# A change to a kernel

A Trainium2 kernel in Tile. Each change is traced through the code before it is run; then its result is given, and at the end why.

## The kernel

This version passes the check below. Parts that the changes do not touch are left out, as marked.

~~~python
import math
from contextlib import ExitStack
import numpy as np
import concourse.bass as bass
import concourse.tile as tile
from concourse import mybir
from concourse.masks import make_identity
from concourse._compat import with_exitstack
F32 = mybir.dt.float32
I32 = mybir.dt.int32
AF = mybir.ActivationFunctionType
ALU = mybir.AluOpType
AX = mybir.AxisListType
PSUM = bass.MemoryType.PSUM
P = 128
D = 256
H = 16
HD = 16
PW = 32
NE = 64
TOPK = 6
CAP = 96
F = 128
SF = 512
LN_EPS = 1e-5
LAMBDA_INIT = 0.8 - 0.6 * math.exp(-0.3 * 0)
LOW = -1.0e30
LOWER = -3.0e38
XPW = D + NE
@with_exitstack
def tile_decoder_layer(
    ctx: ExitStack,
    tc: tile.TileContext,
    x: bass.AP,
    cond: bass.AP,
    cos_t: bass.AP,
    sin_t: bass.AP,
    qkv_w: bass.AP,
    qkv_b: bass.AP,
    out_w: bass.AP,
    out_b: bass.AP,
    xin_wT: bass.AP,
    xin_b: bass.AP,
    xout_wT: bass.AP,
    xout_b: bass.AP,
    lams: list,
    router_wT: bass.AP,
    expert_b: bass.AP,
    w1: bass.AP,
    w2: bass.AP,
    sw1T: bass.AP,
    sw2T: bass.AP,
    out: bass.AP,
):
    nc = tc.nc
    B, T, _ = x.shape
    S = cond.shape[1]
    NI = T // P
    NT = B * T
    assert T == 2 * P and S <= P
# ... lines 61 to 67 stand in the diff
        k, m = src.shape
        t = pool.tile([P, k // P, m], F32, name=name)
        nc.sync.dma_start(out=t, in_=src.rearrange("(c p) m -> p c m", p=P))
        return t
    def row(src, name):
        n = src.shape[0]
        t = const.tile([P, n], F32, name=name)
        nc.scalar.dma_start(out=t, in_=src.unsqueeze(0).to_broadcast([P, n]))
        return t
    w_qkv = weights(qkv_w, "w_qkv")
    b_qk = row(qkv_b[: 2 * D], "b_qk")
    cosr = const.tile([P, NI, HD], F32, name="cosr")
    sinr = const.tile([P, NI, HD], F32, name="sinr")
    nc.scalar.dma_start(out=cosr, in_=cos_t.rearrange("(i p) d -> p i d", p=P))
    nc.scalar.dma_start(out=sinr, in_=sin_t.rearrange("(i p) d -> p i d", p=P))
    w_out = weights(out_w, "w_out")
    b_out = row(out_b, "b_out")
    w_xin = weights(xin_wT, "w_xin")
    b_xqk = row(xin_b[: 2 * D], "b_xqk")
# ... lines 87 to 92 stand in the diff
    nc.scalar.dma_start(out=bv[:, 1, :], in_=xin_b[2 * D :].rearrange("(c p) -> p c", p=P))
    mhalf = const.tile([P, 4], F32, name="mhalf")
    nc.gpsimd.memset(mhalf, -0.5)
    rank_i = const.tile([P, NT // P], I32, name="rank_i")
    nc.gpsimd.iota(rank_i, pattern=[[-P, NT // P]], base=NT, channel_multiplier=-1)
    rank = const.tile([P, NT // P], F32, name="rank")
    nc.vector.tensor_copy(rank, rank_i)
    slot_i = const.tile([P, 1], I32, name="slot_i")
# ... lines 101 to 110 stand in the diff
    lam_p = const.tile([P, 2, HD // 2], F32, name="lam_p")
    lam_q = lam_v.rearrange("p (a b) d -> p a b d", b=2)
    nc.vector.tensor_mul(lam_p, lam_q[:, :, 0, :], lam_q[:, :, 1, :])
    lam_s = const.tile([P, 2], F32, name="lam_s")
    nc.vector.tensor_reduce(lam_s, lam_p, AX.X, ALU.add)
    lam_e = const.tile([P, 2], F32, name="lam_e")
    nc.scalar.activation(lam_e, lam_s, AF.Exp)
    lam = const.tile([P, 1], F32, name="lam")
    nc.vector.tensor_sub(lam, lam_e[:, 0:1], lam_e[:, 1:2])
    nc.vector.tensor_scalar(lam, lam, LAMBDA_INIT, 1.0 - LAMBDA_INIT, ALU.add, ALU.mult)
# ... lines 121 to 127 stand in the diff
                nc.tensor.matmul(
                    ps,
                    lhsT=bv[:, n, c : c + 1].to_broadcast([P, P]),
                    rhs=w[:, c, :],
                    start=(c == 0),
                    stop=(c == D // P - 1),
                )
# ... lines 135 to 185 stand in the diff
            out = []
            for i in range(n):
                t = pads.tile(shape, F32, name=f"{name}{i}")
                nc.gpsimd.memset(t, 0.0)
                for view in ones:
                    nc.vector.memset(view(t), 1.0)
                out.append(t)
            return out
        c0, c1 = slice(HD, HD + 1), slice(HD + 1, HD + 2)
# ... lines 195 to 200 left out
        pad_xv = padded([P, H, PW], "pad_xv", 2, [lambda t: t[:, :, c0]])
        all_vals = []
        for i in range(2):
            t = pads.tile([P, NI, NE + 8], F32, name=f"vals{i}")
# ... lines 205 to 212 stand in the diff
            def __init__(self, b):
                self.b = b
                self.qk, self.v, self.xq, self.xk, self.xv, self.vals = (
                    p[b % len(p)] for p in (pad_qk, pad_v, pad_xq, pad_xk, pad_xv, all_vals)
                )
                self.ps = {}
                self.t = {}
                self.m1, self.e1, self.m2, self.e2 = 0, 10, 40, 50
# ... lines 221 to 228 stand in the diff
                    (-12, "pre", self.rotate, 0),
                    (-11, "mm", self.project_qk, 1),
                    (-10, "pre", self.rotate, 1),
# ... lines 232 to 256 left out
                    (22, "mm", self.transpose, "aT", lambda: self.at),
# ... lines 258 to 260 left out
                    (26, "post", self.stats, 1),
                    (27, "post", self.normalise, 1),
# ... lines 263 to 295 left out
                    (64, "mm", self.transpose, "bT", lambda: self.at),
                    (65, "pre", self.moved, "bT"),
                    (65, "mm", self.project, "bT", "o", w_xout),
                    (66, "pre", self.residual_2),
                    (66, "post", self.stats, 2),
# ... lines 301 to 306 stand in the diff
                    (76, "post", self.route, 1),
                    (78, "post", self.route, 2),
                    (80, "post", self.route, 3),
                    (81, "post", self.route, 4),
# ... lines 311 to 316 stand in the diff
                for i in range(NI):
                    for c in range(D // P):
                        pe.transpose(
                            ps[:, c, i * P : (i + 1) * P], src[:, i, c * P : (c + 1) * P], ident
                        )
            def moved(self, key):
                t = self.t[key] = wk.tile([P, D // P, T], F32, tag="T2", name="T2", bufs=3)
                act.copy(t, self.ps.pop(key))
            def heads(self, key, gg, pad):
                ps = self.ps[key, gg] = bank().rearrange("p (g t) -> p g t", g=2)
                for g in range(2):
                    for i in range(NI):
                        h0 = 4 * (2 * gg + g)
                        pe.transpose(
                            ps[:, g, i * P : (i + 1) * P],
                            pad(i)[:, h0 : h0 + 4, :].rearrange("p h w -> p (h w)"),
                            ident,
                        )
            def heads_moved(self, key, gg):
                tag = "kT" if key == "kT" else "qT"
                t = self.t[key, gg] = wk.tile(
                    [P, 2, T], F32, tag=tag, name=tag, bufs=4 if tag == "kT" else 8
                )
                act.copy(t, self.ps.pop((key, gg)))
            def project(self, key, to, w):
                srcT = self.t.pop(key)
                ps = self.ps[to] = bank().rearrange("p (i m) -> p i m", i=NI)
# ... lines 344 to 352 left out
            def stats(self, n):
                r = self.x1 if n == 1 else self.xpt
                st = small.tile([P, NI, 6], F32, tag="st", name="st")
                self.mv = small.tile([P, NI, 2], F32, tag="mv", name="mv")
                for i in range(NI):
                    dve.bn_stats(st[:, i, :], r[:, i, :D])
                    dve.bn_aggr(self.mv[:, i, :], st[:, i, :])
                rs = small.tile([P, NI], F32, tag="rs", name="rs")
                pool.tensor_scalar(rs, self.mv[:, :, 1], LN_EPS, None, ALU.add)
                self.rstd = small.tile([P, NI], F32, tag="rstd", name="rstd")
                pool.tensor_tensor(self.rstd, rs, mhalf[:, :NI], ALU.pow)
            def normalise(self, n):
                r = self.x1 if n == 1 else self.xpt
                for i in range(NI):
                    dve.tensor_scalar(
                        r[:, i, :D],
                        r[:, i, :D],
                        self.mv[:, i, 0:1],
                        self.rstd[:, i : i + 1],
                        ALU.subtract,
# ... lines 373 to 379 stand in the diff
                for c in range(D // P):
                    pe.matmul(
                        ps,
# ... lines 383 to 389 left out
            def rotate(self, i):
                if i == 0:
                    pool.memset(self.qk[:, :, 0, :, c0], 0.0)
                qkb = wk.tile([P, 2 * H, HD], F32, tag="qkb", name="qkb")
                dve.tensor_add(
                    qkb.rearrange("p a d -> p (a d)"), self.ps.pop(("qk", i)), b_qk
                )
                rc = wk.tile([P, 2 * H, HD], F32, tag="rc", name="rc", bufs=1)
                pool.tensor_mul(rc, qkb, cosr[:, i : i + 1, :].to_broadcast([P, 2 * H, HD]))
                pool.tensor_mul(qkb, qkb, sinr[:, i : i + 1, :].to_broadcast([P, 2 * H, HD]))
                c2 = rc.rearrange("p a (d two) -> p a two d", two=2)
                s2 = qkb.rearrange("p a (d two) -> p a two d", two=2)
# ... lines 402 to 404 left out
            def bias_x(self):
                pool.tensor_add(self.xt, self.xt, both(b_out))
            def put_v(self):
                act.copy(
                    self.v[:, :, :, :HD].rearrange("p i h d -> p (i h) d"),
                    self.ps.pop("v").rearrange("p i (h d) -> p (i h) d", h=H),
                )
            def cond_transpose(self):
                ct = wk.tile([S, D], F32, tag="ct", name="ct")
                nc.sync.dma_start(out=ct, in_=cond[self.b])
                ps = self.ps["c"] = bank().rearrange("p (c t) -> p c t", c=2)
                for c in range(D // P):
                    pe.transpose(ps[:, c, :S], ct[:, c * P : (c + 1) * P], ident[:S, :S])
            def cond_moved(self):
                t = self.t["c"] = wk.tile([P, D // P, S], F32, tag="cT", name="cT", bufs=1)
                act.copy(t, self.ps.pop("c")[:, :, :S])
            def cond_project(self):
                kv = self.ps["kv"] = bank()
# ... lines 423 to 430 left out
            def put_kv(self):
                kvh = self.ps.pop("kv")[:S, :].rearrange("p (a h d) -> p a h d", a=2, h=H)
                bk = b_xqk[:S, D:].rearrange("p (h d) -> p h d", h=H)
                for s in range(2):
                    cols = slice(s * hs, (s + 1) * hs)
                    dve.tensor_add(self.xk[:S, s, :, cols], kvh[:, 0, :, cols], bk[:, :, cols])
                act.copy(self.xv[:S, :, :HD], kvh[:, 1])
            def keys_transpose(self, gg):
                ps = self.ps["k2", gg] = bank().rearrange("p (g t) -> p g t", g=4)
                for g2 in range(2):
                    for s in range(2):
                        h0 = 4 * (2 * gg + g2)
                        pe.transpose(
                            ps[:, 2 * g2 + s, :S],
                            self.xk[:S, s, h0 : h0 + 4, :].rearrange("p h w -> p (h w)"),
                            ident[:S, :S],
                        )
            def keys_moved(self, gg):
                if gg == 0:
                    self.kT2 = wk.tile([P, 4, 2, S], F32, tag="kT2", name="kT2")
                act.copy(
                    self.kT2[:, 2 * gg : 2 * gg + 2].rearrange("p g s k -> p (g s) k"),
                    self.ps.pop(("k2", gg))[:, :, :S],
                )
            def maxima(self, k):
                cross = k >= self.m2
                g, j0 = divmod(2 * (k - (self.m2 if cross else self.m1)), 4)
                sc = scp.tile([P, 2, 512], F32, tag="sc", name="sc")
                qT = self.t["yT" if cross else "qT", g // 2]
                mms = []
                for i in range(NI):
                    for j in range(2):
                        rows = slice(PW * (j0 + j), PW * (j0 + j + 1))
# ... lines 464 to 498 left out
            def weights(self, k):
                cross = k >= self.e2
                g, j0 = divmod(2 * (k - (self.e2 if cross else self.e1)), 4)
                j0 = 2 - j0
                sc = scp.tile([P, 2, 512], F32, tag="sc", name="sc")
                qT = self.t["yT" if cross else "qT", g // 2]
                n = S if cross else P
                mms = []
                for kc in range(2):
                    for j in range(2):
                        rows = slice(PW * (j0 + j), PW * (j0 + j + 1))
                        if cross:
                            lhsT = self.kT2[rows, g, kc, :]
                        else:
                            lhsT = self.t["kT", g // 2][rows, g % 2, kc * P : (kc + 1) * P]
                        mms.append((sc[:n, j, kc * T : (kc + 1) * T], lhsT, qT[rows, g % 2, :]))
                def read():
                    pt = wk.tile([P, 2, 512], F32, tag="pt", name="pt", bufs=4)
                    scale = 1.0 / math.sqrt(hs) if cross else HD**-0.5
                    act.activation(pt[:n], sc[:n], AF.Exp, scale=scale)
                    self.t["pt", g, j0] = pt
                return mms, read
            def values(self, g):
                gg, g2 = divmod(g, 2)
                if g2 == 0:
                    self.ps["av"] = trp.tile([P, 2, T], F32, tag="tr", name="av")
                pts = [self.t.pop(("pt", g, j0)) for j0 in (0, 2)]
                for kc in range(NI):
                    for j in range(4):
                        pe.matmul(
                            self.ps["av"][PW * j : PW * (j + 1), g2, :],
                            lhsT=self.v[:, kc, 4 * g + j, :],
                            rhs=pts[j // 2][:, j % 2, kc * T : (kc + 1) * T],
# ... lines 532 to 534 left out
            def values_moved(self, gg):
                ot = self.t["ot", gg] = wk.tile([P, 2, T], F32, tag="ot", name="ot", bufs=6)
                act.copy(ot, self.ps.pop("av"))
            def back(self, i):
                ps = self.ps["b", i] = bank()
                for g in range(4):
                    pe.transpose(
                        ps[:, g * P : (g + 1) * P],
                        self.t["ot", g // 2][:, g % 2, i * P : (i + 1) * P],
                        ident,
                    )
            def weigh(self, i):
                if i == 0:
                    self.at = wk.tile([P, NI, D], F32, tag="at", name="at")
                pw = self.ps.pop(("b", i)).rearrange("p (h w) -> p h w", h=H)
                rd = small.tile([P, H], F32, tag="rd", name="rd")
                dve.reciprocal(rd, pw[:, :, HD])
                dve.tensor_mul(
                    self.at[:, i, :].rearrange("p (h d) -> p h d", h=H),
                    pw[:, :, :HD],
                    rd.unsqueeze(2).to_broadcast([P, H, HD]),
                )
            def residual_1(self):
                self.x1 = wk.tile([P, NI, D], F32, tag="x1", name="x1", bufs=3)
                dve.tensor_add(self.x1, self.ps.pop("o"), self.xt)
            def put_q(self):
                ps = self.ps.pop("q")
# ... lines 562 to 570 left out
            def xvalues(self, g):
                av = self.ps["av"] = trp.tile([P, 2, T], F32, tag="tr", name="av")
                pts = [self.t.pop(("pt", g, j0)) for j0 in (0, 2)]
                for s in range(2):
                    for j in range(4):
                        pe.matmul(
                            av[PW * j : PW * (j + 1), s, :],
                            lhsT=self.xv[:S, 4 * g + j, :],
                            rhs=pts[j // 2][:S, j % 2, s * T : (s + 1) * T],
# ... lines 580 to 582 left out
            def xvalues_moved(self, g):
                ot = self.t["ot", g] = wk.tile([P, 2, T], F32, tag="ot", name="ot", bufs=6)
                act.copy(ot, self.ps.pop("av"))
            def xback(self, i):
                for s in range(2):
                    ps = self.ps["xb", s] = bank()
                    for g in range(4):
                        pe.transpose(
                            ps[:, g * P : (g + 1) * P],
                            self.t["ot", g][:, s, i * P : (i + 1) * P],
                            ident,
                        )
            def xweigh(self, i):
# ... lines 596 to 602 stand in the diff
                    dve.tensor_mul(rd[:, s, :], rd[:, s, :], coef[:, s, :])
                    dve.tensor_mul(
                        parts[:, s, :].rearrange("p (h d) -> p h d", h=H),
                        pw[:, :, :HD],
                        rd[:, s, :].unsqueeze(2).to_broadcast([P, H, HD]),
                    )
                pool.tensor_sub(self.at[:, i, :], parts[:, 0, :], parts[:, 1, :])
            def residual_2(self):
                self.xpt = wk.tile([P, NI, XPW], F32, tag="xpt", name="xpt")
                dve.tensor_add(self.xpt[:, :, :D], self.ps.pop("o"), self.x1)
            def router(self):
                lg = self.ps["lg"] = bank()[:, : NI * NE].rearrange("p (i e) -> p i e", i=NI)
                srcT = self.t.pop("x2T")
# ... lines 616 to 624 left out
            def sigmoid(self):
                self.sg = small.tile([P, NI, NE], F32, tag="sg", name="sg")
                act.activation(self.sg, self.ps.pop("lg"), AF.Exp, scale=-1.0)
            def route(self, n):
                sg, vl = self.sg, self.vals
                if n == 0:
                    dve.tensor_scalar(sg, sg, 1.0, None, ALU.add)
                    dve.reciprocal(sg, sg)
                elif n == 1:
                    dve.tensor_add(vl[:, :, :NE], sg, both(b_expert))
                    self.best = small.tile([P, NI, 8], F32, tag="best", name="best")
                    for i in range(NI):
                        dve.max(self.best[:, i, :], vl[:, i, :NE])
                    dve.memset(self.best[:, :, TOPK:], LOW)
                elif n == 2:
                    rest = small.tile([P, NI, NE + 8], F32, tag="rest", name="rest")
                    for i in range(NI):
                        dve.match_replace(
                            out=rest[:, i, :],
                            in_to_replace=self.best[:, i, :],
                            in_values=vl[:, i, :],
                            imm_value=LOWER,
                        )
                    sel = self.sel = small.tile([P, NI, NE], F32, tag="sel", name="sel")
                    dve.tensor_tensor(sel, vl[:, :, :NE], rest[:, :, :NE], ALU.not_equal)
                    kt = self.kt = small.tile([P, NI, NE], F32, tag="kt", name="kt")
                    own = rank[:, NI * self.b : NI * (self.b + 1)]
                    pool.tensor_mul(kt, sel, own.unsqueeze(2).to_broadcast([P, NI, NE]))
                elif n == 3:
                    dve.tensor_mul(sg, sg, self.sel)
                else:
                    tot = small.tile([P, NI], F32, tag="tot", name="tot")
                    dve.tensor_reduce(tot, sg, AX.X, ALU.add)
                    dve.tensor_scalar(tot, tot, 1e-20, None, ALU.add)
                    dve.reciprocal(tot, tot)
                    dve.tensor_mul(
                        self.xpt[:, :, D:], sg, tot.unsqueeze(2).to_broadcast([P, NI, NE])
                    )
                    nc.sync.dma_start(
                        out=xp[self.b * T : (self.b + 1) * T, :].rearrange(
                            "(i p) d -> p i d", p=P
                        ),
                        in_=self.xpt,
                    )
            def ranks(self):
# ... lines 670 to 676 stand in the diff
                f(*args)
        for tick in range(min(plan)[0], max(plan)[0] + 1):
            run(tick, "pre")
            pairs = []
            for bt in batches:
                k = tick - TICKS * bt.b
                if bt.m1 <= k < bt.m1 + 8 or bt.m2 <= k < bt.m2 + 8:
                    pairs.append(bt.maxima(k))
                if bt.e1 <= k < bt.e1 + 8 or bt.e2 <= k < bt.e2 + 8:
                    pairs.append(bt.weights(k))
            for n in range(2):
                for mms, _ in pairs:
                    for dst, lhsT, rhs in mms[2 * n : 2 * n + 2]:
                        pe.matmul(dst, lhsT=lhsT, rhs=rhs, start=True, stop=True)
            for _, read in pairs:
                read()
            run(tick, "av")
            run(tick, "mm")
# ... lines 695 to 845 stand in the diff
    ).astype(np.float32)
    angles = (np.arange(seq, dtype=np.float32)[:, None] * freqs[None, :]).astype(np.float64)
    return [np.repeat(f(angles).astype(np.float32), 2, axis=1) for f in (np.cos, np.sin)]
def kernel(**inputs):
# ... lines 850 to 853 left out
    named = {
# ... lines 855 to 862 left out
        "xin_wT": a["L0_xattn_in_proj_weight"].T,
        "xin_b": a["L0_xattn_in_proj_bias"],
        "xout_wT": a["L0_xattn_out_proj_weight"].T,
# ... lines 866 to 870 left out
        "router_wT": a["L0_ffn_router_weight"].T,
        "expert_b": a["L0_ffn_expert_bias"],
        "w1": a["L0_ffn_w1"],
        "w2": a["L0_ffn_w2"],
        "sw1T": a["L0_ffn_sw1"].T,
        "sw2T": a["L0_ffn_sw2"].T,
# ... lines 877 to 886 left out
    lams = [aps.pop(n) for n in ("lq1", "lk1", "lq2", "lk2")]
# ... lines 888 to 891 left out
~~~

## The check

Each version is built for the chip and then run in the instruction-level simulator with its race detector on. The run must end, and the outputs must be finite and agree with the reference within bounds. A version can fail by a data race, a semaphore race, a deadlock, NaN or inf, wrong values, a read of memory that it has not written, or a refusal by the build. The simulator fills memory that was never written with NaN and refuses most reads of bytes that still belong to an earlier tile. Tile gives a tile its slot at its first write; tiles of one tag take their slots in the order in which the code first writes them, while other ready work may be reordered; a deadlock over slots is found when the kernel is built. The race detector takes semaphore waits and drains, with what follows from them, as order. Queue order serves between TensorE's matmuls and transposes, except in the row-tile case below; on another engine it does not order a compute instruction's write after an earlier compute instruction's read, whatever the distance. It also counts as data races, when nothing orders them, two engines on one PSUM bank and 32-partition quadrant, reads included; two matmuls from different row tiles of one tiling mode into one bank and quadrant; and two Pool instructions in which different Q7 cores both read or both write the same 16 partitions, the cores being counted from each operand's start partition. A wait on an engine's compute instruction covers its earlier compute instructions. Most reads of SBUF or PSUM bytes last written under another tensor's name are refused, padding included.

## Change 1, to the kernel above

~~~diff
--- before.py
+++ after.py
@@ -61,7 +61,8 @@
     const = ctx.enter_context(tc.tile_pool(name="const", bufs=1))
     dram = ctx.enter_context(tc.tile_pool(name="dram", bufs=1, space=bass.MemoryType.DRAM))
     xp = dram.tile([NT + CAP, XPW], F32, name="xp")
-    acc = dram.tile([NT + CAP, D], F32, name="acc")
+    acc = [dram.tile([NT + CAP, D], F32, name=f"acc{n}") for n in range(2)]
+    x2T_d = dram.tile([D, NT], F32, name="x2T_d")
     ident = const.tile([P, P], F32, name="ident")
     make_identity(nc, ident)
     def weights(src, name, pool=const):
@@ -87,6 +88,8 @@
     w_xout = weights(xout_wT, "w_xout")
     b_xout = row(xout_b, "b_xout")
     w_router = weights(router_wT, "w_router")
+    w_s1 = weights(sw1T, "w_s1")
+    w_s2 = weights(sw2T, "w_s2")
     b_expert = row(expert_b, "b_expert")
     bv = const.tile([P, 2, D // P], F32, name="bv")
     nc.scalar.dma_start(out=bv[:, 0, :], in_=qkv_b[2 * D :].rearrange("(c p) -> p c", p=P))
@@ -101,10 +104,11 @@
     nc.gpsimd.iota(slot_i, pattern=[[0, 1]], base=0, channel_multiplier=1)
     slot_f = const.tile([P, 1], F32, name="slot_f")
     nc.vector.tensor_copy(slot_f, slot_i)
-    zero = const.tile([CAP, XPW], F32, name="zero")
+    zero = const.tile([P, XPW], F32, name="zero")
     nc.gpsimd.memset(zero, 0.0)
-    nc.scalar.dma_start(out=xp[NT : NT + CAP, :], in_=zero)
-    nc.scalar.dma_start(out=acc[NT : NT + CAP, :], in_=zero[:, :D])
+    nc.scalar.dma_start(out=xp[NT : NT + CAP, :], in_=zero[:CAP])
+    for a in acc:
+        nc.scalar.dma_start(out=a[NT : NT + CAP, :], in_=zero[:CAP, :D])
     lam_v = const.tile([P, 4, HD // 2], F32, name="lam_v")
     for n, v in enumerate(lams):
         nc.scalar.dma_start(out=lam_v[:, n, :], in_=v.unsqueeze(0).to_broadcast([P, HD // 2]))
@@ -121,7 +125,10 @@
     coef = const.tile([P, 2, H], F32, name="coef")
     nc.vector.memset(coef[:, 0, :], 1.0 - LAMBDA_INIT)
     nc.vector.tensor_copy(coef[:, 1, :], lam.to_broadcast([P, H]))
-    with tc.tile_pool(name="bps", bufs=1, space=PSUM) as bps:
+    with (
+        tc.tile_pool(name="bps", bufs=1, space=PSUM) as bps,
+        tc.tile_pool(name="bsb", bufs=1) as bsb,
+    ):
         for n, (w, b) in enumerate(((w_out, b_out), (w_xout, b_xout))):
             ps = bps.tile([P, D], F32, name=f"bps{n}")
             for c in range(D // P):
@@ -135,51 +142,118 @@
             if n == 0:
                 nc.vector.tensor_add(b, ps, b)
             else:
-                more = const.tile([P, D], F32, name="more")
+                more = bsb.tile([P, D], F32, name="more")
                 nc.vector.tensor_sub(lam, coef[:, 0, 0:1], coef[:, 1, 0:1])
                 nc.vector.tensor_scalar(more, ps, lam, None, ALU.mult)
                 nc.vector.tensor_add(b, more, b)
-    keys = const.tile([P, B * P], F32, name="keys")
-    def layer_norm(r, put, small, n=NI):
-        st = small.tile([P, n, 6], F32, tag="st", name="st")
-        mv = small.tile([P, n, 2], F32, tag="mv", name="mv")
-        for i in range(n):
-            nc.vector.bn_stats(st[:, i, :], r[:, i, :])
-            nc.vector.bn_aggr(mv[:, i, :], st[:, i, :])
-        rs = small.tile([P, n], F32, tag="rs", name="rs")
-        nc.gpsimd.tensor_scalar(rs, mv[:, :, 1], LN_EPS, None, ALU.add)
-        rstd = small.tile([P, n], F32, tag="rstd", name="rstd")
-        nc.gpsimd.tensor_tensor(rstd, rs, mhalf[:, :n], ALU.pow)
-        for i in range(n):
-            nc.vector.tensor_scalar(
-                put(i), r[:, i, :], mv[:, i, 0:1], rstd[:, i : i + 1], ALU.subtract, ALU.mult
+    class InOrder:
+        def __init__(self, engine):
+            self.engine, self.last = engine, None
+        def __getattr__(self, name):
+            f = getattr(self.engine, name)
+            def call(*args, **kwargs):
+                ins = f(*args, **kwargs)
+                if self.last is not None:
+                    tc.add_manual_dep(
+                        ins.ins,
+                        self.last.name,
+                        mybir.DependencyInfo(
+                            mybir.DependencyClass.NoSync, mybir.DependencyReason.DATA
+                        ),
+                        reason="program order",
+                    )
+                self.last = ins.ins
+                return ins
+            return call
+    pe, dve, act, pool = (InOrder(e) for e in (nc.tensor, nc.vector, nc.scalar, nc.gpsimd))
+    ffn = ctx.enter_context(tc.tile_pool(name="ffn", bufs=2))
+    scp = ctx.enter_context(tc.tile_pool(name="scp", bufs=2, space=PSUM))
+    trp = ctx.enter_context(tc.tile_pool(name="trp", bufs=4, space=PSUM))
+    def bank():
+        return trp.tile([P, 512], F32, tag="tr", name="tr")
+    GROUP = 4
+    NR = CAP // 8
+    found = [const.tile([P, CAP + GROUP * P], F32, name=f"found{n}") for n in range(2)]
+    nc.gpsimd.memset(found[0], 0.0)
+    def best_round(step, dst, src):
+        n, out = divmod(step, 2)
+        if out == 0:
+            dve.max(dst[:, 8 * n : 8 * n + 8], src)
+        elif n < NR - 1:
+            dve.match_replace(
+                out=src,
+                in_to_replace=dst[:, 8 * n : 8 * n + 8],
+                in_values=src,
+                imm_value=-1.0,
             )
+    TB = min(512, NT)
+    NQ = TB // P
+    NBLK = NT // TB
+    ys = {}
+    def shared(ypool):
+        def load(k):
+            t = ffn.tile([P, D // P, TB], F32, tag="x2T", name="x2T")
+            nc.sync.dma_start(
+                out=t,
+                in_=x2T_d[:, k * TB : (k + 1) * TB].rearrange("(c p) t -> p c t", p=P),
+            )
+            return t
+        def gelu(hp, gT):
+            act.activation(gT, hp[:, :, :TB], AF.Gelu_apprx_tanh)
+        def keep(k, q2, ps):
+            if q2 == 0:
+                ys[k] = ypool().tile([P, NQ, D], F32, tag="y", name="y")
+            act.copy(ys[k][:, 2 * q2 : 2 * q2 + 2, :], ps)
+        before = None
+        loaded = {0: load(0)}
+        gTs = {}
+        for k in range(NBLK + 1):
+            for f2 in range(2):
+                if k == NBLK:
+                    continue
+                if f2 == 1 and k + 1 < NBLK:
+                    loaded[k + 1] = load(k + 1)
+                if before:
+                    before()
+                hp = scp.tile([P, 2, 512], F32, tag="sc", name="h")
+                for f in range(2):
+                    f0 = (2 * f2 + f) * P
+                    for c in range(D // P):
+                        pe.matmul(
+                            hp[:, f, :TB],
+                            lhsT=w_s1[:, c, f0 : f0 + P],
+                            rhs=loaded[k][:, c, :],
+                            start=(c == 0),
+                            stop=(c == D // P - 1),
+                        )
+                gT = gTs[k, f2] = ffn.tile([P, 2, TB], F32, tag="gT", name="gT", bufs=4)
+                before = lambda hp=hp, gT=gT: gelu(hp, gT)
+                yield
+            for q2 in range(NQ // 2):
+                if k == 0:
+                    continue
+                if before:
+                    before()
+                ps = bank().rearrange("p (q d) -> p q d", q=2)
+                for q in range(2):
+                    for f in range(SF // P):
+                        pe.matmul(
+                            ps[:, q, :],
+                            lhsT=gTs[k - 1, f // 2][
+                                :, f % 2, (2 * q2 + q) * P : (2 * q2 + q + 1) * P
+                            ],
+                            rhs=w_s2[:, f, :],
+                            start=(f == 0),
+                            stop=(f == SF // P - 1),
+                        )
+                before = lambda k=k, q2=q2, ps=ps: keep(k - 1, q2, ps)
+                yield
+        before()
+        yield
     with ExitStack() as one:
         pads = one.enter_context(tc.tile_pool(name="pads", bufs=1))
         wk = one.enter_context(tc.tile_pool(name="wk", bufs=2))
         small = one.enter_context(tc.tile_pool(name="small", bufs=2))
-        scp = one.enter_context(tc.tile_pool(name="scp", bufs=2, space=PSUM))
-        trp = one.enter_context(tc.tile_pool(name="trp", bufs=4, space=PSUM))
-        class InOrder:
-            def __init__(self, engine):
-                self.engine, self.last = engine, None
-            def __getattr__(self, name):
-                f = getattr(self.engine, name)
-                def call(*args, **kwargs):
-                    ins = f(*args, **kwargs)
-                    if self.last is not None:
-                        tc.add_manual_dep(
-                            ins.ins,
-                            self.last.name,
-                            mybir.DependencyInfo(
-                                mybir.DependencyClass.NoSync, mybir.DependencyReason.DATA
-                            ),
-                            reason="program order",
-                        )
-                    self.last = ins.ins
-                    return ins
-                return call
-        pe, dve, act, pool = (InOrder(e) for e in (nc.tensor, nc.vector, nc.scalar, nc.gpsimd))
         hs = HD // 2
         TICKS = 16
         def padded(shape, name, n, ones=()):
@@ -205,8 +279,6 @@
             nc.vector.memset(t, LOW)
             all_vals.append(t)
         plan = {}
-        def bank():
-            return trp.tile([P, 512], F32, tag="tr", name="tr")
         def both(v):
             return v.unsqueeze(1).to_broadcast([P, NI, v.shape[1]])
         class Batch:
@@ -221,8 +293,9 @@
                 for tick, part, f, *args in self.steps():
                     plan.setdefault((TICKS * b + tick, part), []).append((f, args))
             def steps(self):
-                return [
-                    (-26, "pre", self.load),
+                b = self.b
+                out = [
+                    (-19, "pre", self.load),
                     (-14, "mm", self.transpose, "xT", lambda: self.xt),
                     (-13, "pre", self.moved, "xT"),
                     (-13, "mm", self.project_qk, 0),
@@ -301,6 +374,7 @@
                     (67, "post", self.normalise, 2),
                     (68, "mm", self.transpose, "x2T", lambda: self.xpt),
                     (70, "pre", self.moved, "x2T"),
+                    (70, "pre", self.store),
                     (72, "mm", self.router),
                     (73, "pre", self.sigmoid),
                     (73, "post", self.route, 0),
@@ -311,6 +385,9 @@
                     (80, "mm", self.ranks),
                     (82, "pre", self.ranks_moved),
                 ]
+                if b % GROUP == GROUP - 1 and b < B - 1:
+                    out += [(83 + n, "post", self.merge, n) for n in range(2 * NR)]
+                return out
             def transpose(self, key, src):
                 src = src()
                 ps = self.ps[key] = bank().rearrange("p (c t) -> p c t", c=D // P)
@@ -373,7 +450,7 @@
                         ALU.mult,
                     )
             def load(self):
-                self.xt = wk.tile([P, NI, D], F32, tag="xt", name="xt", bufs=4)
+                self.xt = wk.tile([P, NI, D], F32, tag="xt", name="xt", bufs=3)
                 nc.sync.dma_start(out=self.xt, in_=x[self.b].rearrange("(i p) d -> p i d", p=P))
             def project_qk(self, i):
                 ps = self.ps["qk", i] = bank()
@@ -596,7 +673,7 @@
                 if i == 0:
                     self.at = wk.tile([P, NI, D], F32, tag="at", name="at")
                 rd = small.tile([P, 2, H], F32, tag="rd2", name="rd2")
-                parts = wk.tile([P, 2, D], F32, tag="parts", name="parts")
+                parts = wk.tile([P, 2, D], F32, tag="parts", name="parts", bufs=1)
                 for s in range(2):
                     pw = self.ps.pop(("xb", s)).rearrange("p (h w) -> p h w", h=H)
                     dve.reciprocal(rd[:, s, :], pw[:, :, HD])
@@ -670,7 +747,25 @@
                 kps = self.ps["k"] = bank()[:, :P]
                 pe.transpose(kps, self.kt.rearrange("p i e -> p (i e)"), ident)
             def ranks_moved(self):
-                act.copy(keys[:, self.b * P : (self.b + 1) * P], self.ps.pop("k"))
+                m, n = divmod(self.b, GROUP)
+                at = CAP + n * P
+                act.copy(found[m % 2][:, at : at + P], self.ps.pop("k"))
+            def merge(self, n):
+                m = self.b // GROUP
+                best_round(n, found[(m + 1) % 2], found[m % 2])
+            def store(self):
+                cols = slice(self.b * T, (self.b + 1) * T)
+                nc.sync.dma_start(
+                    out=x2T_d[:, cols].rearrange("(c p) t -> p c t", p=P), in_=self.t["x2T"]
+                )
+                nc.sync.dma_start(
+                    out=acc[0][cols, :].rearrange("(i p) d -> p i d", p=P),
+                    in_=self.xpt[:, :, :D],
+                )
+                nc.sync.dma_start(
+                    out=acc[1][cols, :].rearrange("(i p) d -> p i d", p=P),
+                    in_=zero[:, :D].unsqueeze(1).to_broadcast([P, NI, D]),
+                )
         batches = [Batch(b) for b in range(B)]
         def run(tick, part):
             for f, args in plan.pop((tick, part), ()):
@@ -695,151 +790,190 @@
             run(tick, "post")
         assert not plan
     with ExitStack() as two:
+        ypool = two.enter_context(tc.tile_pool(name="ypool", bufs=NBLK))
         wpool = two.enter_context(tc.tile_pool(name="wpool", bufs=1))
-        ew = two.enter_context(tc.tile_pool(name="ew", bufs=3))
-        wk = two.enter_context(tc.tile_pool(name="wk2", bufs=3))
-        small = two.enter_context(tc.tile_pool(name="small2", bufs=4))
-        hps = two.enter_context(tc.tile_pool(name="hps", bufs=2, space=PSUM))
-        mps = two.enter_context(tc.tile_pool(name="mps", bufs=4, space=PSUM))
-        w_s1 = weights(sw1T, "w_s1", wpool)
-        w_s2 = weights(sw2T, "w_s2", wpool)
-        half = wpool.tile([P, CAP], F32, name="half")
+        ew = two.enter_context(tc.tile_pool(name="ew", bufs=2))
+        wk = two.enter_context(tc.tile_pool(name="wk2", bufs=2))
+        small = two.enter_context(tc.tile_pool(name="small2", bufs=3))
+        pieces = shared(lambda: ypool)
+        m = B // GROUP
+        half = found[m % 2]
+        for n in range(2 * NR):
+            best_round(n, half, found[(m - 1) % 2])
         merged = wpool.tile([NE, 2 * CAP], F32, name="merged")
         first = wpool.tile([NE, CAP], F32, name="first")
-        def best_round(n, dst, src):
-            nc.vector.max(dst[:, 8 * n : 8 * n + 8], src)
-            if n < CAP // 8 - 1:
-                nc.vector.match_replace(
-                    out=src,
-                    in_to_replace=dst[:, 8 * n : 8 * n + 8],
-                    in_values=src,
-                    imm_value=-1.0,
-                )
-        NR = CAP // 8
-        TB = min(512, NT)
-        NQ = TB // P
-        NBLK = NT // TB
-        for k in range(NBLK):
-            for n in range(NR * k // NBLK, NR * (k + 1) // NBLK):
-                best_round(n, half, keys)
-            rows = slice(k * TB, (k + 1) * TB)
-            x2 = wk.tile([P, NQ, D], F32, tag="x2", name="x2")
-            nc.sync.dma_start(out=x2, in_=xp[rows, :D].rearrange("(q p) d -> p q d", p=P))
-            x2T = wk.tile([P, D // P, TB], F32, tag="x2T", name="x2T", bufs=2)
-            for c in range(D // P):
-                ps = mps.tile([P, 512], F32, tag="m", name="m")
-                for q in range(NQ):
-                    nc.tensor.transpose(
-                        ps[:, q * P : (q + 1) * P], x2[:, q, c * P : (c + 1) * P], ident
-                    )
-                nc.scalar.copy(x2T[:, c, :], ps[:, :TB])
-            gT = wk.tile([P, SF // P, TB], F32, tag="gT", name="gT", bufs=2)
-            for f2 in range(SF // P // 2):
-                hp = hps.tile([P, 2, 512], F32, tag="h", name="h")
-                for f in range(2):
-                    f0 = (2 * f2 + f) * P
-                    for c in range(D // P):
-                        nc.tensor.matmul(
-                            hp[:, f, :TB],
-                            lhsT=w_s1[:, c, f0 : f0 + P],
-                            rhs=x2T[:, c, :],
-                            start=(c == 0),
-                            stop=(c == D // P - 1),
-                        )
-                nc.scalar.activation(gT[:, 2 * f2 : 2 * f2 + 2, :], hp[:, :, :TB], AF.Gelu_apprx_tanh)
-            y = wk.tile([P, NQ, D], F32, tag="y", name="y")
-            for q2 in range(NQ // 2):
-                ps = mps.tile([P, 512], F32, tag="m", name="m").rearrange("p (q d) -> p q d", q=2)
-                for q in range(2):
-                    for f in range(SF // P):
-                        nc.tensor.matmul(
-                            ps[:, q, :],
-                            lhsT=gT[:, f, (2 * q2 + q) * P : (2 * q2 + q + 1) * P],
-                            rhs=w_s2[:, f, :],
-                            start=(f == 0),
-                            stop=(f == SF // P - 1),
-                        )
-                nc.vector.tensor_add(
-                    y[:, 2 * q2 : 2 * q2 + 2, :], ps, x2[:, 2 * q2 : 2 * q2 + 2, :]
-                )
-            nc.sync.dma_start(out=acc[rows, :].rearrange("(q p) d -> p q d", p=P), in_=y)
-        nc.vector.tensor_copy(merged[:, :CAP], half[:NE, :])
-        nc.sync.dma_start(out=merged[:, CAP:], in_=half[NE:, :])
-        for n in range(NR):
+        nc.sync.dma_start(out=merged[:, CAP:], in_=half[NE:, :CAP])
+        dve.tensor_copy(merged[:, :CAP], half[:NE, :CAP])
+        for n in range(2 * NR):
             best_round(n, first, merged)
-        fps = mps.tile([P, 512], F32, tag="m", name="m")
-        nc.tensor.transpose(fps[:CAP, :NE], first, ident[:NE, :NE])
-        empty = wpool.tile([CAP, NE], F32, name="empty")
-        nc.vector.tensor_scalar(
-            empty, fps[:CAP, :NE], 0.0, slot_f[:CAP, :], ALU.is_equal, ALU.mult
-        )
-        token = wpool.tile([CAP, NE], F32, name="token")
-        nc.vector.tensor_scalar(token, fps[:CAP, :NE], -1.0, float(NT), ALU.mult, ALU.add)
+        EG = 4
+        AHEAD = 8
+        START = 10
         idx = wpool.tile([CAP, NE], I32, name="idx")
-        nc.vector.tensor_add(idx, token, empty)
+        def find():
+            fps = bank()
+            pe.transpose(fps[:CAP, :NE], first, ident[:NE, :NE])
+            empty = wpool.tile([CAP, NE], F32, name="empty")
+            dve.tensor_scalar(
+                empty, fps[:CAP, :NE], 0.0, slot_f[:CAP, :], ALU.is_equal, ALU.mult
+            )
+            token = wpool.tile([CAP, NE], F32, name="token")
+            dve.tensor_scalar(token, fps[:CAP, :NE], -1.0, float(NT), ALU.mult, ALU.add)
+            dve.tensor_add(idx, token, empty)
         def gather(e):
-            xs = wk.tile([CAP, XPW], F32, tag="xs", name="xs", bufs=AHEAD + 2)
-            nc.gpsimd.indirect_dma_start(
+            xs = wk.tile([CAP, XPW], F32, tag="xs", name="xs", bufs=AHEAD + 4)
+            pool.indirect_dma_start(
                 out=xs,
                 out_offset=None,
                 in_=xp[:, :],
                 in_offset=bass.IndirectOffsetOnAxis(ap=idx[:, e : e + 1], axis=0),
             )
             return xs
-        EG = 4
-        AHEAD = 6
-        gathered = [gather(e) for e in range(AHEAD)]
-        for eg in range(NE // EG):
+        def expert_weights(eg):
             es = slice(eg * EG, (eg + 1) * EG)
             w1t = ew.tile([P, EG, D // P, F], F32, tag="w1t", name="w1t")
             nc.sync.dma_start(out=w1t, in_=w1[es].rearrange("e (c p) f -> p e c f", p=P))
             w2t = ew.tile([P, EG, D], F32, tag="w2t", name="w2t")
-            nc.scalar.dma_start(out=w2t, in_=w2[es].rearrange("e p d -> p e d"))
-            for k in range(EG):
-                e = eg * EG + k
-                if e + AHEAD < NE:
-                    gathered.append(gather(e + AHEAD))
-                xs = gathered[e]
-                ps = mps.tile([P, 512], F32, tag="m", name="m")
-                pv = ps[:, : 2 * CAP].rearrange("p (c t) -> p c t", c=2)
-                for c in range(D // P):
-                    nc.tensor.transpose(
-                        pv[:, c, :], xs[:, c * P : (c + 1) * P], ident[:CAP, :CAP]
-                    )
-                xsT = wk.tile([P, D // P, CAP], F32, tag="xsT", name="xsT")
-                nc.vector.tensor_copy(xsT, pv)
-                ps = mps.tile([P, 512], F32, tag="m", name="m")
-                for c in range(D // P):
-                    nc.tensor.matmul(
-                        ps[:, :CAP],
-                        lhsT=w1t[:, k, c, :],
-                        rhs=xsT[:, c, :],
-                        start=(c == 0),
-                        stop=(c == D // P - 1),
-                    )
-                hT = wk.tile([P, CAP], F32, tag="hT", name="hT")
-                nc.scalar.activation(hT, ps[:, :CAP], AF.Gelu_apprx_tanh)
-                ps = mps.tile([P, 512], F32, tag="m", name="m")
-                nc.tensor.matmul(ps[:CAP, :D], lhsT=hT, rhs=w2t[:, k, :], start=True, stop=True)
-                ys = wk.tile([CAP, D], F32, tag="ys", name="ys", bufs=6)
-                nc.vector.tensor_scalar(
-                    ys, ps[:CAP, :D], xs[:, D + e : D + e + 1], None, ALU.mult
-                )
-                nc.gpsimd.indirect_dma_start(
-                    out=acc[:, :],
-                    out_offset=bass.IndirectOffsetOnAxis(ap=idx[:, e : e + 1], axis=0),
-                    in_=ys,
-                    in_offset=None,
-                    compute_op=ALU.add,
-                )
+            nc.sync.dma_start(out=w2t, in_=w2[es].rearrange("e p d -> p e d"))
+            return w1t, w2t
+        class Pair:
+            def __init__(self, n):
+                self.es = (2 * n, 2 * n + 1)
+            def turn(self):
+                self.ps = bank()[:, : 4 * CAP].rearrange("p (e c t) -> p e c t", e=2, c=2)
+                for k, e in enumerate(self.es):
+                    for c in range(D // P):
+                        pe.transpose(
+                            self.ps[:, k, c, :],
+                            gathered[e][:, c * P : (c + 1) * P],
+                            ident[:CAP, :CAP],
+                        )
+            def turned(self):
+                self.xsT = wk.tile([P, 2, D // P, CAP], F32, tag="xsT", name="xsT")
+                dve.tensor_copy(self.xsT, self.ps)
+            def up(self):
+                self.ps = bank()[:, : 2 * CAP].rearrange("p (e t) -> p e t", e=2)
+                for k, e in enumerate(self.es):
+                    for c in range(D // P):
+                        pe.matmul(
+                            self.ps[:, k, :],
+                            lhsT=weights_of[e // EG][0][:, e % EG, c, :],
+                            rhs=self.xsT[:, k, c, :],
+                            start=(c == 0),
+                            stop=(c == D // P - 1),
+                        )
+            def gelu(self):
+                self.hT = wk.tile([P, 2, CAP], F32, tag="hT", name="hT")
+                act.activation(self.hT, self.ps, AF.Gelu_apprx_tanh)
+            def down(self):
+                self.ps = bank()[:CAP].rearrange("p (e d) -> p e d", e=2)
+                for k, e in enumerate(self.es):
+                    pe.matmul(
+                        self.ps[:, k, :],
+                        lhsT=self.hT[:, k, :],
+                        rhs=weights_of[e // EG][1][:, e % EG, :],
+                        start=True,
+                        stop=True,
+                    )
+            def scatter(self):
+                ye = wk.tile([CAP, 2, D], F32, tag="ye", name="ye", bufs=3)
+                for k, e in enumerate(self.es):
+                    dve.tensor_scalar(
+                        ye[:, k, :],
+                        self.ps[:, k, :],
+                        gathered[e][:, D + e : D + e + 1],
+                        None,
+                        ALU.mult,
+                    )
+                    pool.indirect_dma_start(
+                        out=acc[k][:, :],
+                        out_offset=bass.IndirectOffsetOnAxis(ap=idx[:, e : e + 1], axis=0),
+                        in_=ye[:, k, :],
+                        in_offset=None,
+                        compute_op=ALU.add,
+                    )
         flat = out.flatten_outer_dims()
-        for k in range(NBLK):
+        def fetch(k):
             rows = slice(k * TB, (k + 1) * TB)
-            r = wk.tile([P, NQ, D], F32, tag="x2", name="x2")
-            nc.sync.dma_start(out=r, in_=acc[rows, :].rearrange("(q p) d -> p q d", p=P))
-            y = wk.tile([P, NQ, D], F32, tag="y", name="y")
-            layer_norm(r, lambda i: y[:, i, :], small, NQ)
-            nc.scalar.dma_start(out=flat[rows, :].rearrange("(q p) d -> p q d", p=P), in_=y)
+            sums = []
+            for n in range(2):
+                a = wk.tile([P, NQ, D], F32, tag=f"a{n}", name=f"a{n}")
+                nc.sync.dma_start(out=a, in_=acc[n][rows, :].rearrange("(q p) d -> p q d", p=P))
+                sums.append(a)
+            return sums
+        def finish(k, sums):
+            y = ys[k]
+            pool.tensor_add(sums[0], sums[0], sums[1])
+            dve.tensor_add(y, y, sums[0])
+            st = small.tile([P, NQ, 6], F32, tag="st", name="st")
+            mv = small.tile([P, NQ, 2], F32, tag="mv", name="mv")
+            for q in range(NQ):
+                dve.bn_stats(st[:, q, :], y[:, q, :])
+                dve.bn_aggr(mv[:, q, :], st[:, q, :])
+            rs = small.tile([P, NQ], F32, tag="rs", name="rs")
+            pool.tensor_scalar(rs, mv[:, :, 1], LN_EPS, None, ALU.add)
+            rstd = small.tile([P, NQ], F32, tag="rstd", name="rstd")
+            pool.tensor_tensor(rstd, rs, mhalf[:, :NQ], ALU.pow)
+            off = small.tile([P, NQ], F32, tag="off", name="off")
+            pool.tensor_tensor(off, mv[:, :, 0], rstd, ALU.mult)
+            pool.tensor_scalar(off, off, -1.0, None, ALU.mult)
+            o = wk.tile([P, NQ, D], F32, tag="o", name="o")
+            def put():
+                for q in range(NQ):
+                    act.activation(
+                        o[:, q, :],
+                        y[:, q, :],
+                        AF.Identity,
+                        scale=rstd[:, q : q + 1],
+                        bias=off[:, q : q + 1],
+                    )
+                rows = slice(k * TB, (k + 1) * TB)
+                nc.sync.dma_start(out=flat[rows, :].rearrange("(q p) d -> p q d", p=P), in_=o)
+            return put
+        NP = NE // 2
+        pairs = [Pair(n) for n in range(NP)]
+        gathered, weights_of = {}, {}
+        END = START + NP + 3
+        puts, sums, done = [], {}, 0
+        slot = 0
+        more = True
+        while more or done < NBLK or puts:
+            n = slot - START
+            if 0 <= n - 1 < NP:
+                pairs[n - 1].turned()
+            if 0 <= n - 2 < NP:
+                pairs[n - 2].gelu()
+            if 0 <= n - 3 < NP:
+                pairs[n - 3].scatter()
+            while puts:
+                puts.pop(0)()
+            if slot == 2:
+                for eg in range(2):
+                    weights_of[eg] = expert_weights(eg)
+            if slot == START - 3:
+                find()
+                for e in range(AHEAD):
+                    gathered[e] = gather(e)
+            if slot >= END:
+                for k in range(done, min(done + 2, NBLK)):
+                    if k not in sums:
+                        sums[k] = fetch(k)
+                if done < NBLK and done in ys:
+                    puts.append(finish(done, sums[done]))
+                    done += 1
+            more = next(pieces, "end") != "end" if more else False
+            if 0 <= n < NP:
+                pairs[n].turn()
+                for e in range(2 * n + AHEAD, min(2 * n + AHEAD + 2, NE)):
+                    gathered[e] = gather(e)
+            if 0 <= n - 1 < NP:
+                pairs[n - 1].up()
+            if 0 <= n - 2 < NP:
+                pairs[n - 2].down()
+                if n % 2 == 1 and (n - 2) // 2 + 2 < NE // EG:
+                    eg = (n - 2) // 2 + 2
+                    weights_of[eg] = expert_weights(eg)
+            slot += 1
 def _rotary(seq):
     freqs = np.power(
         np.float32(10000.0), np.arange(0, HD, 2, dtype=np.float32) / np.float32(HD)
~~~

### Trace

1. The hunks in order.
- `acc` becomes two DRAM tiles; `x2T_d` is new.
- `w_s1`, `w_s2` move into `const`.
- `zero` grows to P partitions; both `acc` tails are zeroed.
- `more` moves to pool `bsb`.
- `keys` and `layer_norm` go; `InOrder`, `scp`, `trp`, `bank` move to kernel scope; new are pool `ffn`, `found[0..1]`, a half-step `best_round` and generator `shared`.
- `load` moves to tick -19; `store` enters at tick 70; `merge` runs at ticks 83 to 106 of every fourth batch but the last.
- `xt` goes from 4 to 3 slots, `parts` to 1.
- `ranks_moved` writes `found[m % 2]`.
- Phase two becomes a slot loop over `Pair`, `shared`, `fetch`, `finish`, all through `InOrder`, with `ypool` at `bufs=NBLK`.

2. Sizes. B is not printed. The kernel name carries `e32`; if B = 32, then NT = 8192, TB = 512, NQ = 4, NBLK = 16. That value is assumed below.

3. Does SBUF suffice in phase two? Per partition: `ypool` 16 × 4 KiB = 64; `ew` 2 × (4 + 4) = 16; `xs` 12 × 1280 B = 15; `xsT` 3; `hT` 1.5; `ye` 6; `a0`, `a1`, `o` 8 each = 24; `ffn` 2 × 4 + 4 × 4 = 24; `wpool` about 2. That is about 156 KiB. `const`: weights 6 + 2 + 6 + 2 + 0.5 + 4 + 4 = 24.5, bias rows about 6.3, `found` 2 × 2432 B, `zero` 1.25, `ident` 0.5, about 38. The sum is about 195 KiB against about 208 usable (the Trainium skill, "SBUF — State Buffer"), so it fits. In phase one the change adds 8 + 24 + 4.75 and removes `keys` 16, `more` 1, `xt` 2, `parts` 2: net about +16 KiB if `ffn` counts from its opening. The `pads` shapes are left out, so that total cannot be formed and the question stays open. PSUM is `scp` 4 banks plus `trp` 4, opened after `bps` closes: 8 of 8.

4. Is `found` written before it is read? `found[0]` is memset whole. Batches 0 to 3 write columns 96 to 607 of `found[0]`. Batch 3 merges at global ticks 131 to 154 into `found[1][:, :96]`; step 23 has `n = 11`, `out = 1` and emits nothing. Batch 4 copies into `found[1][:, 96:224]` at tick 146, outside the merge's destination. Batch 7 copies at 194 and merges from 195, reading `found[1]` fully written. Batch 8 overwrites `found[0][:, 96:224]` at 210, after the merge that ended at 154, and all four blocks are rewritten by 258. Batch 31 has no merge; phase two takes `m = 8`, `half = found[0]`, source `found[1]`, whose head came from batch 27's merge (m = 6). The ping-pong is consistent. Empty slots: each round removes eight values, zeros included, and the initial 96 zeros carry forward, so -1.0 never reaches a destination.

5. Slots of `xt`. Batch b loads at 16b − 19, batch b + 3 at 16b + 29. The reader `residual_1` lies between `(22, ... "aT")` and `(26, ... stats, 1)`, before 29, so the slot is free. `parts` has its last reader, `pool.tensor_sub`, within the same `xweigh` call; one slot serialises without a cycle.

6. `store` reads `self.t["x2T"]` right after `moved` at tick 70, before `router` pops it at 72. `self.xpt[:, :, :D]` was normalised at 67; `route` later writes only `[:, :, D:]`. The source `zero[:, :D]` repeats along a later dim with step 0; the Trainium skill, "DMA: Bandwidth & Descriptors", allows a source to repeat. Each destination element is named once.

7. PSUM tag `tr` in phase two, 4 slots, every engine that uses it in program order. `shared` yields: k = 0 gives slots 0, 1; block k ≥ 1 gives slots 4k − 2 to 4k + 1, the last two taking a bank; k = 16 gives slots 62, 63, and slot 64 runs the final `before()`. In slot s, `turned` reads T(s−1), `gelu` reads U(s−1), `scatter` reads D(s−1), all emitted first; then `before()` reads S(s−1) ahead of `bank()`. Allocation per slot is S, T, U, D: at most four, and each needs only a bank released by a reader already emitted. Those readers depend on slot s−1 matmuls. No cycle forms. `self.ps` is rebound in time: `up` follows `turned`, `down` follows `gelu`. `find` at slot 7 takes a bank read at once by three `dve` instructions, behind the 46 selection instructions, which need only `found` and one DMA.

8. `gT`, 4 slots: block k allocates two; `gelu` of (k, 0) is emitted at the next piece and needs the slot of (k−2, 0), read by the down matmuls during block k − 1. Free. The second `gelu` of block k − 1 is emitted by `before()` long before its reader. `x2T` load k + 1 needs the slot of k − 1, whose matmuls are earlier. The call `keep(k - 1, q2, ps)` fills `ys[0..15]`, sixteen tiles in sixteen slots.

9. `xs`, 12 slots. Gathers 0 to 7 at slot 7. At n, after `turn`, experts 2n + 8, 2n + 9 are gathered; scatters emitted so far cover pairs up to n − 3, that is experts up to 2n − 5. Live: 2n − 4 to 2n + 9, fourteen tiles. At n = 0 experts 8, 9; at n = 1 experts 10, 11, filling twelve. At n = 2 `gather(12)` needs the slot of expert 0. The last reader of `gathered[0]` is `dve.tensor_scalar(ye[:, k, :], self.ps[:, k, :], gathered[e][:, D + e : D + e + 1], ...)` in `scatter` at n = 3. Does that reader wait on the stuck Pool queue? It needs `down` of pair 0 (PE, n = 2), a `ye` slot, and earlier `dve` work: `turned` of pair 2, whose `turn` reads experts 4, 5. None needs `gather(12)`. It runs, expert 0 is released, `gather(12)` issues; likewise 13 after the k = 1 multiply.

10. Does the lag close a cycle later through `ye`, 3 slots? Pool order: gathers of n, then scatter DMAs of pair n − 2, then gathers of n + 1. Gathers of n need the multiplies of pair n − 2, which need the `ye` slot of pair n − 5, whose DMAs precede in Pool order. Those multiplies also follow `turned` of pair n, reading experts 2n, 2n + 1, gathered at n − 4. The multiplies of pair n − 2 thus lead back only to earlier Pool work, so the shortage only stalls.

11. Expert weights, 2 slots. Group eg serves pairs 2eg, 2eg + 1. At n = 3, `down` of pair 1 is emitted, then eg = 0 + 2 loads into group 0's slots; first use is `up` of pair 4 at n = 5. At n = 29, eg = 15. All groups load.

12. Tail. The last scatter is n = 34, slot 44; END = 45. At slot 45 `done = 0` is in `ys`; block d finishes at slot 45 + d at the earliest. Is `ys[d]` complete when the key appears? `keep` q2 = 0 of block d is emitted at slot 4d + 5, q2 = 1 at 4d + 6 (block 15: slots 63, 64). At slot 45 + d the key test needs 4d + 5 < 45 + d, true to d = 13: slot 58, first half at 57, second half emitted by `next(pieces)` in slot 58, which comes after `finish`. Check: block 13's down pieces belong to k = 14, slots 56, 57; `keep` q2 = 0 runs at slot 57, q2 = 1 at slot 58. At slot 58 `done` is 13 (d = 12 at slot 57 had keeps at 53, 54). `13 in ys` holds, and `dve.tensor_add(y, y, sums[0])` reads all of `ys[13]` while `[:, 2:4, :]` has no writer yet. Each `y` has a fresh slot, and the later `act.copy` is ordered after this read.

13. With NBLK ≤ 13 this collision does not arise; with NBLK = 16 it is fixed by program order, and repeats for blocks 14 and 15.

14. Weighing. The phase-one SBUF total is unknown and could refuse the build first; `bufs` cuts suggest it is close. On the printed lines with B = 32, the certain fault is the read of the unwritten half of `ys[13]`, bytes last held by phase-one tiles, which the simulator refuses. That is the forecast.

Verdict before the run: it reads memory that it has not written, or goes out of bounds (chance of passing: 22 in 100).

### Result

The version read memory that it had not written, or went out of bounds.

~~~text
RuntimeError: Attempt to read data for sbuf tensor y_21307 (id: 2618) accessed memory that's potentially conflicting with
  - pad_qk1_175 (line 262, id: 38)
~~~

## Trying a fix

Step 12 found this: `finish` admits a block on `done in ys`, after `keep` with q2 = 0 only. The refused `y_21307` (id 2618) is likely `ys[13]`; its unwritten half still lies on `pad_qk1_175` (id 38, line 262), a phase-one pad.

~~~diff
--- before.py
+++ after.py
@@ -191,4 +191,5 @@
     NBLK = NT // TB
     ys = {}
+    full = set()
     def shared(ypool):
         def load(k):
@@ -205,4 +206,6 @@
                 ys[k] = ypool().tile([P, NQ, D], F32, tag="y", name="y")
             act.copy(ys[k][:, 2 * q2 : 2 * q2 + 2, :], ps)
+            if q2 == NQ // 2 - 1:
+                full.add(k)
         before = None
         loaded = {0: load(0)}
@@ -959,5 +962,5 @@
                     if k not in sums:
                         sums[k] = fetch(k)
-                if done < NBLK and done in ys:
+                if done < NBLK and done in full:
                     puts.append(finish(done, sums[done]))
                     done += 1
~~~

A block now enters `full` only after its last `act.copy`, so with 16 blocks those numbered 13, 14 and 15 finish at slots 59, 63 and 65 with both halves written. No tile is added, and the `a0`, `a1` and `o` slots are still released by readers already emitted. The loop still ends. The remaining risk is a race or a value error that the refused read hid, in the scatters or in the merges. Chance of passing: 84 in 100.

The patched version passed the check.

The run confirms that raising the flag after the last `act.copy` ends the refused read, and that the rest passes with it; that the block was 13 stays likely, and the patched version was not run on a chip. It cures the fault. With B = 32 the `finish` of blocks 13, 14 and 15 moves from slots 58, 62 and 64 to 59, 63 and 65. Entering `ys[k]` only after the last copy would do too.

## Why change 1 failed

Tile orders a reader only after writers emitted before it; a test on a Python dict decides only when the reader is emitted. The earlier kernel emitted both writes of `y` in one loop body, ahead of the DMA that stored it. A chip would be harmed too (not run): `bn_stats` would take statistics from stale bytes, and the late copy would overwrite the summed rows.

The trace in hindsight. Step 12 decided it; its slots 57 and 58 recount correctly. Step 5 holds: the line that schedules `residual_1` is left out, but `stats` at tick 26 reads `self.x1`, which `residual_1` makes, so `residual_1` is emitted by 16b + 26, before 16b + 29. Step 1 is false in "all through `InOrder`": `fetch` and `expert_weights` issue their DMAs with `nc.sync`, outside it, and so do the loads in `shared`. Step 7 is false in "three `dve` instructions": only the two `dve.tensor_scalar` calls in `find` read the bank, while `dve.tensor_add(idx, token, empty)` reads SBUF tiles. Neither slip changes the forecast. From step 2 on, every number that depends on the batch count, the slots of step 12 among them, rests on the assumed B = 32. The first run reached the simulator, so the SBUF doubt of steps 3 and 14 and the slot cycles of steps 7 to 10 are settled: the build accepted them. The patched version ran to the end, so no race or wrong value stood behind the refused read.

To carry over. When a Python condition, such as a key in a dict, decides when a consumer is emitted, and its tile is filled in several emitted pieces, check that the consumer is emitted after the last piece that it reads, by running the slot numbers to the block where the consumer catches up with the producer.
